# A change to a kernel

A Trainium2 kernel in raw Bass for eight cores. Each change is traced through the code before it is run; then its result is given, and at the end why.

## The inputs

From the reference program:

~~~python
kernel_name = 'mk_seq_postln_d1_jaxref_1024_5d4c30'
~~~

The reference program's inputs, by name, type and shape, before any split over the cores:

~~~text
L0_attn_hidden_states: float32 [16, 2048, 1024]
L0_attn_ln1_g: float32 [1024]
L0_attn_ln1_b: float32 [1024]
L0_attn_wq: float32 [1024, 1024]
L0_attn_bq: float32 [1024]
L0_attn_wk: float32 [1024, 1024]
L0_attn_bk: float32 [1024]
L0_attn_wv: float32 [1024, 1024]
L0_attn_bv: float32 [1024]
L0_attn_wproj: float32 [1024, 1024]
L0_attn_bproj: float32 [1024]
L0_attn_ln2_g: float32 [1024]
L0_attn_ln2_b: float32 [1024]
L0_attn_w1: float32 [1024, 4096]
L0_attn_b1: float32 [4096]
L0_attn_w2: float32 [4096, 1024]
L0_attn_b2: float32 [1024]
L0_ffn_router_w: float32 [8, 1024]
L0_ffn_Wg: float32 [8, 2816, 1024]
L0_ffn_Wu: float32 [8, 2816, 1024]
L0_ffn_Wd: float32 [8, 1024, 2816]
~~~

## The kernel

This version passes the check below. Parts that the changes do not touch are left out, as marked.

~~~python
import numpy as np
import ml_dtypes
from contextlib import ExitStack
import concourse.bass as bass
import concourse.mybir as mybir
from concourse.bass_utils import run_bass_kernel_spmd
from concourse.bass import IndirectOffsetOnAxis
from concourse.alu_op_type import AluOpType as ALU
F32 = mybir.dt.float32
BF16 = mybir.dt.bfloat16
I32 = mybir.dt.int32
U32 = mybir.dt.uint32
AF = mybir.ActivationFunctionType
AX = mybir.AxisListType
HID = 1024
HD = 64
EPS = 1e-5
E_EXP = 8
I_MOE = 2816
I_FFN = 4096
KB = 1024
TB = 128
SKIP = float(1 << 22)
NW1, NW2 = 4, 2
NWC = NW1 + NW2
def windows_for(S):
    return [(max(0, i - 128), min(S, i + 384)) for i in range(0, S, 256)]
def alpha_table(S):
    wins = windows_for(S)
    nw = len(wins)
    al = np.arange(256, dtype=np.float64) / 255.0
    row = np.zeros(512 * nw, dtype=np.float64)
    for w, (start, end) in enumerate(wins):
        L = end - start
        ov = 0 if w == 0 else 256
# ... lines 36 to 43 left out
    row = np.concatenate([row[0:1024], row[512 * (nw - 1):]])
    out = np.broadcast_to(row.astype(np.float32), (128, 1536))
    return np.ascontiguousarray(out.astype(ml_dtypes.bfloat16))
def build_program(S=2048, NSEQ=2):
    nc = bass.Bass("TRN2", target_bir_lowering=False)
    NT = S // 128
    NFB = NSEQ * S // 512
    wins = windows_for(S)
    NW = len(wins)
    NTOK = NSEQ * S
    NTA = NTOK // 128
    NBLK = 2 * NTOK // TB + E_EXP - 1
    INFO_ROWS = E_EXP * NTOK + NBLK * TB
# ... lines 57 to 62 left out
    wq = din("wq", [HID, HID], F32)
# ... lines 64 to 73 left out
    d_alpha = din("c_alpha", [128, 1536], BF16)
    d_sel = din("c_sel", [128, 32 * 128], BF16)
    d_ln1 = din("c_ln1", [128, 16], F32)
    d_ln2 = din("c_ln2", [128, 16], F32)
    d_bv = din("c_bv", [128, HID], F32)
# ... lines 79 to 98 left out
    with ctx:
        base = (nc.sbuf_base + 31) // 32 * 32
        def place(name, shape, dtype, offset):
            return nc.alloc_sbuf_tensor_at(name, list(shape), dtype, offset=base + offset)
        def sem(name):
            return ctx.enter_context(nc.semaphore(name))
        PB = 200 * KB
        ident = place("ident", [128, 128], BF16, PB)
        ones = place("ones", [128, 128], BF16, PB + 256)
# ... lines 108 to 111 left out
        spot = {"at": PB + 960}
        def small(name, width, dtype):
            at = spot["at"]
            spot["at"] = at + (width * (2 if dtype is BF16 else 4) + 31) // 32 * 32
            return place(name, [128, width], dtype, at)
        c_ln1 = small("c_ln1", 16, F32)
        mx = small("mx", 48, F32)
        nm = [small(f"nm{b}", 128, BF16) for b in range(2)]
# ... lines 120 to 141 left out
        rowi = [small(f"rowi{b}", 8, I32) for b in range(2)]
        info_o = [small(f"info_o{b}", 32, I32) for b in range(2)]
        info_g = [small(f"info_g{b}", 4, I32) for b in range(4)]
# ... lines 145 to 159 left out
        wbs = small("wbs", 72, F32)
        wbd = small("wbd", 72, F32)
        vidx = small("vidx", 72, I32)
        W1 = 32 * KB
        xnT = place("xnT", [128, 8 * S], BF16, 0)
# ... lines 165 to 184 stand in the diff
        c_bproj = place("bproj", [128, HID], F32, W1 + 20 * KB)
        c_b2c = place("b2c", [128, HID], F32, W1 + 24 * KB)
        c_pb2 = place("pb2", [128, HID], F32, W1 + 28 * KB)
        xbA = [place(f"xbA{b}", [128, HID], F32, W1 + 32 * KB + b * 4 * KB) for b in range(2)]
        w1s = place("w1s", [128, 8 * I_FFN], BF16, 0)
        w2s = place("w2s", [128, 32 * HID], BF16, 64 * KB)
        h1T = place("h1T", [128, 32 * 512], BF16, 128 * KB)
        xn2T = place("xn2T", [128, 8 * 512], BF16, 160 * KB)
        xn2 = [place(f"xn2{b}", [128, HID], BF16, 168 * KB + b * 2 * KB) for b in range(2)]
        o_in = [place(f"o_in{b}", [128, HID], BF16, 172 * KB + b * 2 * KB) for b in range(4)]
        rt = [place(f"rt{b}", [128, HID], F32, 180 * KB + b * 4 * KB) for b in range(3)]
        x1b = [place(f"x1b{b}", [128, HID], BF16, 192 * KB + b * 2 * KB) for b in range(2)]
        x1T = [place(f"x1T{b}", [128, HID], BF16, 196 * KB + b * 2 * KB) for b in range(2)]
        wup = [place(f"wup{c}", [128, 11264], BF16, c * 22 * KB) for c in range(NW1)]
        wdn = [place(f"wdn{c}", [128, 11264], BF16, (88 + c * 22) * KB) for c in range(NW2)]
        xgt = [place(f"xgt{b}", [128, HID], BF16, 132 * KB + b * 2 * KB) for b in range(2)]
        xgT = [place(f"xgT{b}", [128, HID], BF16, 136 * KB + b * 2 * KB) for b in range(2)]
# ... lines 202 to 204 left out
        rg = [place(f"rg{b}", [128, HID], F32, 156 * KB + b * 4 * KB) for b in range(2)]
        outb = [place(f"outb{b}", [128, HID], F32, 164 * KB + b * 4 * KB) for b in range(2)]
        widx = place("widx", [128, NBLK * NWC], I32, 172 * KB)
# ... lines 208 to 210 left out
        pp = [ctx.enter_context(nc.psum_tensor(f"pp{i}", [128, 1024], F32)) for i in range(4)]
        psb = [pp[i // 2][:, 512 * (i % 2):512 * (i % 2) + 512] for i in range(8)]
        pbT = psb[7].bitcast(BF16)
        pbX = [psb[6].bitcast(BF16), pbT]
        pbL = psb[3].bitcast(BF16)
# ... lines 216 to 221 left out
        s_bv = sem("bv_in")
# ... lines 223 to 227 left out
        s_e0 = sem("ln1_transpose_out")
        s_w = [sem(f"w_in{b}") for b in range(2)]
        s_qkmm = sem("qkv_mm")
        s_qkev = sem("qk_out")
        s_vev = sem("v_out")
        s_mxm = sem("row_scores_mm")
        s_mxr = sem("row_max")
        s_nm = sem("row_max_tile")
        s_mtr = sem("row_max_transposed")
        s_mte = sem("row_max_out")
        s_ac = sem("att_const_in")
# ... lines 239 to 245 stand in the diff
        s_xu = [sem(f"xu_in{b}") for b in range(2)]
        s_pmm = sem("proj_mm")
        s_pev = sem("proj_out")
        s_pst = [sem(f"proj_stored{b}") for b in range(2)]
        s_w1 = [sem(f"w1_in{c}") for c in range(8)]
# ... lines 251 to 298 left out
        def stage_end(eng, who):
            n = stages["n"].get(who, 0) + 1
            stages["n"][who] = n
            eng.drain().then_inc(s_stage, 1)
            eng.wait_ge(s_stage, 5 * n)
# ... lines 304 to 316 stand in the diff
                                 (c_b1, d_b1), (c_tri, d_tri), (c_iota, d_iota), (c_ln2, d_ln2), (c_ln1, d_ln1)):
                    sp.dma_start(out=dst[:], in_=src).then_inc(s_const, 16)
            for tt in range(NT):
                n = s * NT + tt
# ... lines 321 to 331 stand in the diff
                b = n % 2
                v.wait_ge(*x_in(n))
                for h in range(2):
                    v.bn_stats(bst1[:, 6 * h:6 * h + 6], x0t[n % 3][:, 512 * h:512 * h + 512])
                v.drain()
                v.bn_aggr(mv1[b][:], bst1[:])
                v.drain()
                v.tensor_scalar(var1[b][:], mv1[b][:, 1:2], EPS, None, ALU.add).then_inc(s_var1, 1)
            def norm(tt):
                n = s * NT + tt
                b = n % 2
                v.wait_ge(s_rs1, n + 1)
                if n >= 2:
                    v.wait_ge(s_t0, n - 1)
                v.tensor_scalar(xn1[b][:], x0t[n % 3][:], mv1[b][:, 0:1], rs1[b][:],
                                ALU.subtract, ALU.mult).then_inc(s_xn1, 1)
# ... lines 348 to 354 stand in the diff
                    return
                for part in range(0 if j else 1, 3 if j < NKV - 1 else 2):
# ... lines 357 to 383 stand in the diff
                for b in range(2):
                    v.memset(nm[b][:], 0.0)
            stats(0)
            for tt in range(4):
# ... lines 388 to 394 stand in the diff
                    stats(4 * tb + 4 + i // 4)
                if tb < 3 and i % 4 == 2:
# ... lines 397 to 406 stand in the diff
                n = s * NT + tt
                a.wait_ge(s_t0, n + 1)
                for kk in range(8):
                    lo = S * kk + 128 * tt
                    i = a.activation(xnT[:, lo:lo + 128], pbL[:, 128 * kk:128 * kk + 128], AF.Identity,
                                     bias=c_ln1[:, 8 + kk:9 + kk], scale=c_ln1[:, kk:kk + 1])
                i.then_inc(s_e0, 1)
            def row_max_out(t):
                n = s * NT + t
                a.wait_ge(s_mtr, n + 1)
                a.activation(mT[:, 128 * t:128 * t + 128], pbL[:, 0:128], AF.Copy).then_inc(s_mte, 1)
            if s == 0:
                a.wait_ge(s_zero, 1)
                a.dma_start(out=info_hbm.rearrange("(p n) f -> p (n f)", p=128), in_=skipt[:]).then_inc(s_zst, 16)
# ... lines 421 to 423 left out
            for G in range(96):
                tb, i = G // 16, G % 16
                if G < 64:
                    dst, bias = (qT, c_bq) if i < 8 else (kT, c_bk)
                    j = i % 8
                    a.wait_ge(s_qkmm, s * 96 + G + 1)
                    a.activation(dst[:, S * j + 512 * tb:S * j + 512 * tb + 512], psb[G % 3], AF.Identity,
# ... lines 431 to 492 stand in the diff
            if s == 0:
                t.wait_ge(s_const, 16 * 9)
            for tt in range(4):
                ln1_rows(tt)
            for G in range(96):
                tb, i, pk = G // 16, G % 16, G % 3
                if i == 0 and tb < 4:
                    t.wait_ge(s_e0, s * NT + 4 * tb + 4)
                if G == 0:
                    t.wait_ge(s_w[0], 16 * (2 * s + 1))
                if G == 8:
                    t.wait_ge(s_w[1], 16 * (s + 1))
                if G == 64:
                    t.wait_ge(s_w[0], 16 * (2 * s + 2))
                if G >= 67:
# ... lines 508 to 516 stand in the diff
                        m = t.matmul(psb[pk], wb[:, 1024 * kk + 128 * j:1024 * kk + 128 * j + 128],
                                     xnT[:, S * kk + 512 * tb:S * kk + 512 * tb + 512],
                                     start=(kk == 0), stop=(kk == 7))
                    else:
                        tt, ob = (G - 64) // 2, G % 2
                        m = t.matmul(psb[pk], xnT[:, S * kk + 128 * tt:S * kk + 128 * tt + 128],
                                     wbuf[0][:, 1024 * kk + 512 * ob:1024 * kk + 512 * ob + 512],
# ... lines 524 to 537 stand in the diff
        tiles_to = np.concatenate([[0], np.cumsum([ktiles[w] for w, hp in units])]).astype(int).tolist()
        NS = tiles_to[-1]
        def sp_att(sp, s):
            pass
        w_up2, wub2, w_dn2, wdb2 = (w.rearrange("r (a c) -> (r a) c", c=512).rearrange("(q a) c -> q (a c)", a=4)
                                    for w in (w_up, wub_hbm, w_dn, wdb_hbm))
        NCU, NCD = E_EXP * NW1 * 11 // 2, E_EXP * NW2 * 11 // 2
        w12 = [(w1b_hbm.rearrange("r (a c) -> (r a) c", c=2048), w1.rearrange("r (a c) -> (r a) c", c=2048)),
# ... lines 546 to 553 stand in the diff
                g.wait_ge(s_cv[i % 4], 16 * (i // 4))
            if i < NCF:
                (dst, src), r = w12[i // 16], 128 * (i % 16)
            elif i < NCF + NCU:
                dst, src, r = wub2, w_up2, 128 * (i - NCF)
            else:
                dst, src, r = wdb2, w_dn2, 128 * (i - NCF - NCU)
            g.dma_start(out=dst[r:r + 128, :], in_=src[r:r + 128, :]).then_inc(s_cv[i % 4], 16)
        def pool_att(g, s):
            g.dma_start(out=wbufP[:].rearrange("p (kk o) -> p kk o", kk=8),
# ... lines 564 to 570 stand in the diff
                L, c0, n = end - start, S * hp + start, s * NS + tiles_to[u] + kt
                dst = pp[n % 2]
                if n >= 2:
                    t.wait_ge(s_ex, n - 1)
                for r in range(2):
                    k = 128 * (16 * (w % 2) + 2 * hp + r)
                    t.matmul(dst[:, 512 * r:512 * r + L], c_sel[64 * r:64 * r + 64, k:k + 128],
                             mT[64 * r:64 * r + 64, start:end], start=True, stop=False)
                for r in range(2):
# ... lines 580 to 585 stand in the diff
                L, n = end - start, s * NU + u
                if kt == 0 and n >= 2:
# ... lines 588 to 613 stand in the diff
                n = s * NU + u
                b = n % 2
                if step == 0:
# ... lines 617 to 624 stand in the diff
            for u, (w, hp) in enumerate(units):
                L, n = wins[w][1] - wins[w][0], s * NU + u
                for kt in range(ktiles[w]):
                    m = s * NS + tiles_to[u] + kt
                    if kt == 0 and n >= 2:
                        a.wait_ge(s_av, n - 1)
                    a.wait_ge(s_sc, m + 1)
                    a.activation(ex[n % 2][kt][:].rearrange("p (r q) -> p r q", r=2)[:, :, 0:L],
                                 pp[m % 2][:].rearrange("p (r q) -> p r q", r=2)[:, :, 0:L], AF.Exp,
# ... lines 634 to 645 stand in the diff
                v.wait_ge(s_wr, n + 1)
# ... lines 647 to 662 stand in the diff
            for tt in range(NT):
                b, n = tt % 2, s * NT + tt
                sp.wait_ge(s_pev, 2 * n + 2)
                sp.dma_start(out=base_hbm[128 * n:128 * n + 128, :], in_=base_t[b][:]).then_inc(s_pst[b], 16)
                sp.dma_start(out=o_hbm[128 * n:128 * n + 128, :], in_=o_bf[b][:]).then_inc(s_pst[b], 16)
            for b in range(2):
                sp.wait_ge(s_pst[b], 32 * (s + 1) * NT // 2)
        def act_proj(a, s):
            for tt in range(NT):
                if tt >= 2:
                    a.wait_ge(s_pev, s * 2 * NT + 2 * (tt - 1))
                a.dma_start(out=x0t2[tt % 2][:], in_=x[s, 128 * tt:128 * tt + 128, :]).then_inc(s_xu[tt % 2], 16)
        def dve_proj(v, s):
            v.wait_ge(s_pc, 32 * (s + 1))
            v.tensor_add(c_pb2[:], c_bproj[:], c_b2c[:])
# ... lines 678 to 685 stand in the diff
                    pk = (g + 1) % 2
                    lo, hi = 512 * ob, 512 * ob + 512
                    v.wait_ge(s_pmm, s * 2 * NT + g + 1)
                    if ob == 0 and s * NT + tt >= 2:
                        v.wait_ge(s_pst[b], 32 * (s * NT // 2 + tt // 2))
# ... lines 691 to 696 stand in the diff
                tt, ob, pk = g // 2, g % 2, (g + 1) % 2
                if g >= 2:
                    t.wait_ge(s_pev, s * 2 * NT + g - 1)
                for kk in range(8):
                    i = t.matmul(psb[pk][:], ctxT[:, S * kk + 128 * tt:S * kk + 128 * tt + 128],
                                 wbufP[:, 1024 * kk + 512 * ob:1024 * kk + 512 * ob + 512],
                                 start=(kk == 0), stop=(kk == 7))
                i.then_inc(s_pmm, 1)
        def sp_ffn(sp):
            def o_rows(k):
                for ti in range(4):
                    n = 4 * k + ti
                    if k:
                        sp.wait_ge(s_xn, n - 3)
                    sp.dma_start(out=o_in[ti][:], in_=o_hbm[128 * n:128 * n + 128, :]).then_inc(s_oin[ti], 16)
            def base_rows(n):
                if n >= 3:
                    sp.wait_ge(s_rst[n % 3], 16 * (n // 3))
                    sp.wait_ge(s_x1b, n - 2)
                sp.dma_start(out=rt[n % 3][:], in_=base_hbm[128 * n:128 * n + 128, :]).then_inc(s_bs[n % 3], 16)
# ... lines 717 to 719 left out
            for k in range(NFB):
                if k + 1 < NFB:
                    o_rows(k + 1)
                for ti in range(4):
                    n = 4 * k + ti
                    sp.wait_ge(s_x1, n + 1)
                    sp.dma_start(out=r_hbm[128 * n:128 * n + 128, :], in_=rt[n % 3][:]).then_inc(s_rst[n % 3], 16)
                    sp.wait_ge(s_x1b, n + 1)
                    sp.dma_start(out=xb_hbm[128 * n:128 * n + 128, :], in_=x1b[n % 2][:]).then_inc(s_xst[n % 2], 16)
                    if n + 3 < NTA:
                        base_rows(n + 3)
            for b in range(3):
                sp.wait_ge(s_rst[b], 16 * ((NTA + 2 - b) // 3))
            for b in range(2):
                sp.wait_ge(s_xst[b], 16 * NTA // 2)
        def act_ffn(a):
# ... lines 736 to 744 left out
            for k in range(NFB):
                for ii in range(32):
                    a.wait_ge(s_f1, 32 * k + ii + 1)
                    a.activation(h1T[:, 512 * ii:512 * ii + 512], psb[(40 * k + ii) % 4][:], AF.Gelu,
# ... lines 749 to 755 left out
        pbY = psb[6][:].bitcast(BF16)
        def pe_ffn(t):
            def ln2_rows(n):
# ... lines 759 to 761 left out
                for j in range(8):
                    i = t.transpose(pbT[:, 128 * j:128 * j + 128], xn2[n % 2][:, 128 * j:128 * j + 128], ident[:])
# ... lines 764 to 779 left out
            def rank(k):
# ... lines 781 to 784 left out
                t.matmul(psb[4][:, 32:64], ones[:], maskb[:], start=True, stop=True).then_inc(s_rk, 1)
# ... lines 786 to 829 left out
        def dve_ffn(v):
            def stats2(k):
# ... lines 832 to 839 left out
                v.tensor_scalar(var2[:], mv2[:].rearrange("p (t f) -> p t f", f=2)[:, :, 1], EPS, None,
                                ALU.add).then_inc(s_var2, 1)
            def norm2(n):
# ... lines 843 to 846 left out
                v.tensor_scalar(xn2[n % 2][:], o_in[ti][:], mv2[:, 2 * ti:2 * ti + 1], rs2[:, ti:ti + 1],
                                ALU.subtract, ALU.mult).then_inc(s_xn, 1)
# ... lines 849 to 855 left out
            def ffn_out(k, gi):
# ... lines 857 to 861 left out
                v.tensor_tensor(ap, psb[(40 * k + 32 + gi) % 4][:], ap, ALU.add).then_inc(s_f2ev, 1)
                v.drain()
                v.bn_stats(bst[:, 6 * h:6 * h + 6], ap)
            def ln3(n):
# ... lines 866 to 869 left out
                v.tensor_scalar(var_e[b][:], mv[b][:, 1:2], EPS, None, ALU.add).then_inc(s_var3, 1)
                v.wait_ge(s_rs3, n + 1)
                v.tensor_scalar(rt[n % 3][:], rt[n % 3][:], mv[b][:, 0:1], rst[b][:],
                                ALU.subtract, ALU.mult).then_inc(s_x1, 1)
# ... lines 874 to 882 left out
            def route(k):
# ... lines 884 to 889 left out
                v.tensor_copy(lg4[:], psb[5][:, 0:32]).then_inc(s_lgc, 1)
# ... lines 891 to 908 left out
                v.tensor_tensor(maskb[:].rearrange("p (t e) -> p t e", t=4), ohv[:, :, 0, :], ohv[:, :, 1, :],
                                ALU.add).then_inc(s_rmk, 1)
# ... lines 911 to 923 left out
                for ti in range(4):
                    dst = bases[:, 8 * ti + 8:8 * ti + 16] if ti < 3 else base8[:]
# ... lines 926 to 1048 left out
        def pool_moe(g, bc_info, bc_wu, bc_wd, bc_tok):
# ... lines 1050 to 1053 left out
            def down_in(b, c):
                at = NWC * b + NW1 + c
# ... lines 1056 to 1121 left out
        def pe_moe(t):
# ... lines 1123 to 1140 left out
            for b in range(NBLK):
                xT = xgT[b % 2]
                t.wait_ge(s_te, 7 * b if b else 1)
                for c in range(NG):
# ... lines 1145 to 1147 left out
                    for kk in range(8):
                        piece, at = (8 * c + kk) // NU8, (8 * c + kk) % NU8
# ... lines 1150 to 1175 left out
        def act_moe(a):
            def x_rows(b):
                m = 7 * b - 1 if b else 0
                a.wait_ge(s_xtr, b + 1)
                a.activation(xgT[b % 2][:], pbX[m % 2], AF.Copy).then_inc(s_te, 1)
            def h_rows(b, j):
# ... lines 1182 to 1184 left out
                a.activation(hT[:, 512 * j:512 * j + w], pbX[m % 2][:, 0:w], AF.Copy).then_inc(s_te, 1)
# ... lines 1186 to 1201 left out
        def dve_moe(v):
            def finish(b):
                v.wait_ge(s_rstd, b + 1)
                if b >= 2:
                    v.wait_ge(s_ysc[b % 2], 16 * (b // 2))
                v.tensor_scalar(outb[b % 2][:], rg[b % 2][:], mv[b % 2][:, 0:1], rst[b % 2][:],
                                ALU.subtract, ALU.mult).then_inc(s_ob, 1)
            for b in range(NBLK):
                for j in range(6):
# ... lines 1211 to 1214 left out
                    ups = psb[(NG * b + 2 * j + 1) % 4][:, 0:512] if j < 5 else psb[(NG * b + 10) % 4][:, 256:512]
                    v.wait_ge(s_silu, n + 1)
                    v.wait_ge(s_p1, NG * b + min(2 * j + 2, NG))
                    v.tensor_tensor(h_tm[:, 512 * j:512 * j + w], silu_t[n % 2][:, 0:w], ups,
                                    ALU.mult).then_inc(s_h, 1)
                v.wait_ge(s_rg[b % 2], 16 * (b // 2 + 1))
                for half in range(2):
                    ap = rg[b % 2][:, 512 * half:512 * half + 512]
                    v.wait_ge(s_dn, 2 * b + half + 1)
                    v.scalar_tensor_tensor(ap, psb[4 + half][:], info_g[b % 4][:, 3:4].bitcast(F32), ap,
                                           ALU.mult, ALU.add).then_inc(s_dev, 1)
# ... lines 1226 to 1230 left out
                v.tensor_scalar(var_e[b % 2][:], mv[b % 2][:, 1:2], EPS, None, ALU.add).then_inc(s_var, 1)
            finish(NBLK - 1)
        block = ctx.enter_context(nc.Block())
        @block.tensor
        def pe_program(t):
            with nc.allow_low_precision(reason="bf16 operands per problem tolerance"):
                for s in range(NSEQ):
# ... lines 1238 to 1247 left out
        def act_program(a):
            with nc.allow_low_precision(reason="bf16 operands per problem tolerance"):
                for s in range(NSEQ):
# ... lines 1251 to 1260 left out
        def dve_program(v):
            with nc.allow_low_precision(reason="bf16 operands per problem tolerance"):
                for s in range(NSEQ):
# ... lines 1264 to 1274 left out
        def pool_program(g):
            bc_info = g.to_reg(INFO_ROWS - 1)
            bc_wu = g.to_reg(E_EXP * NW1 * 128 - 1)
            bc_wd = g.to_reg(E_EXP * NW2 * 128 - 1)
            bc_tok = g.to_reg(NTOK - 1)
            for s in range(NSEQ):
                pool_qkv(g, s)
# ... lines 1282 to 1287 stand in the diff
            pool_moe(g, bc_info, bc_wu, bc_wd, bc_tok)
        @block.sync
        def sp_program(sp):
            for s in range(NSEQ):
                sp_qkv(sp, s)
                stage_end(sp, "sp")
                sp_att(sp, s)
                stage_end(sp, "sp")
                sp_proj(sp, s)
                stage_end(sp, "sp")
            sp_ffn(sp)
            stage_end(sp, "sp")
# ... lines 1300 to 1306 left out
def iota_table(ntok):
# ... lines 1308 to 1314 left out
    t[:, 152:216] = np.tril(np.ones((8, 8), np.float32)).reshape(1, 64)
# ... lines 1316 to 1333 left out
def _prep_inputs(kw, shard_x, w_up, w_dn):
    bf = ml_dtypes.bfloat16
    rep = lambda a: np.ascontiguousarray(
        np.broadcast_to(np.asarray(a, np.float32), (128, a.shape[-1])))
    S = shard_x.shape[1]
    m = {
        "x": np.ascontiguousarray(shard_x, dtype=np.float32),
        "wq": np.ascontiguousarray(kw["L0_attn_wq"], np.float32),
# ... lines 1342 to 1350 left out
        "c_ones": np.ones((128, 128), dtype=np.float32).astype(bf),
        "c_alpha": alpha_table(S),
        "c_sel": sel_table(),
# ... lines 1354 to 1370 left out
def kernel(**kw):
    x_full = np.asarray(kw["L0_attn_hidden_states"], np.float32)
    B, S, _ = x_full.shape
# ... lines 1374 to 1380 left out
~~~

## The check

Each version is built for the chip and then run in the instruction-level simulator with its race detector on. The run must end, and the outputs must be finite and agree with the reference within bounds. A version can fail by a data race, a semaphore race, a deadlock, NaN or inf, wrong values, a read of memory that it has not written, or a refusal by the build. The simulator fills memory that was never written with NaN and refuses most reads of bytes that still belong to an earlier tile.

## Change 1, to the kernel above

~~~diff
--- before.py
+++ after.py
@@ -165,20 +165,20 @@
         ctxT = place("ctx", [128, 8 * S], BF16, 0)
         qT = place("qT", [128, 8 * S], BF16, W1)
         kT = place("kT", [128, 8 * S], BF16, W1 + 32 * KB)
-        v_aug = place("v_aug", [128, NT * 1536], BF16, 96 * KB)
-        wbuf = [place(f"wbuf{b}", [128, 8 * 1024], BF16, 144 * KB + b * 16 * KB) for b in range(2)]
-        skipt = place("skipt", [128, INFO_ROWS * 4 // 128], I32, 144 * KB)
-        x0t = [place(f"x0t{b}", [128, HID], F32, 176 * KB + b * 4 * KB) for b in range(3)]
-        xn1 = [place(f"xn1{b}", [128, HID], BF16, 188 * KB + b * 2 * KB) for b in range(2)]
-        c_bv = place("bv", [128, HID], F32, 192 * KB)
-        mT = place("mT", [128, S], BF16, 196 * KB)
-        ex = [[place(f"ex{b}{kt}", [128, 1024], BF16, (144 + 8 * b + 2 * kt) * KB) for kt in range(4)]
+        v_tm = place("v_tm", [128, NT * 1024], BF16, 96 * KB)
+        wbuf = [place(f"wbuf{b}", [128, 8 * 1024], BF16, 128 * KB + b * 16 * KB) for b in range(2)]
+        skipt = place("skipt", [128, INFO_ROWS * 4 // 128], I32, 128 * KB)
+        ex = [[place(f"ex{b}{kt}", [128, 1024], BF16, (128 + 8 * b + 2 * kt) * KB) for kt in range(4)]
               for b in range(2)]
-        c_sel = place("sel_row", [128, 32 * 128], BF16, 160 * KB)
-        c_alpha = place("alpha", [128, 1536], BF16, 168 * KB)
-        tmp256 = [place(f"tmp{b}", [128, 256], BF16, 171 * KB + b * 512) for b in range(2)]
-        rec = [place(f"rec{b}", [128, 512], F32, 172 * KB + b * 2 * KB) for b in range(2)]
-        wbufP = place("wbufP", [128, 8 * 1024], BF16, 176 * KB)
+        wbufP = place("wbufP", [128, 8 * 1024], BF16, 144 * KB)
+        x0t = [place(f"x0t{b}", [128, HID], F32, 160 * KB + b * 4 * KB) for b in range(3)]
+        xn1 = [place(f"xn1{b}", [128, HID], BF16, 172 * KB + b * 2 * KB) for b in range(2)]
+        c_bv = place("bv", [128, HID], F32, 176 * KB)
+        mT = place("mT", [128, S], BF16, 180 * KB)
+        c_sel = place("sel_row", [128, 32 * 128], BF16, 184 * KB)
+        c_alpha = place("alpha", [128, 1536], BF16, 192 * KB)
+        tmp256 = [place(f"tmp{b}", [128, 256], BF16, 195 * KB + b * 512) for b in range(2)]
+        rec = [place(f"rec{b}", [128, 512], F32, 196 * KB + b * 2 * KB) for b in range(2)]
         base_t = [place(f"base{b}", [128, HID], F32, W1 + b * 4 * KB) for b in range(2)]
         o_bf = [place(f"obf{b}", [128, HID], BF16, W1 + 8 * KB + b * 2 * KB) for b in range(2)]
         x0t2 = [place(f"x0u{b}", [128, HID], F32, W1 + 12 * KB + b * 4 * KB) for b in range(2)]
@@ -239,7 +239,9 @@
         s_sc = sem("score_mm")
         s_ex = sem("exp_out")
         s_av = sem("value_mm")
+        s_ln = sem("den_read")
         s_wr = sem("den_inverse")
+        s_xa = sem("x_plus_bproj")
         s_ctx = sem("ctx_read")
         s_wp = sem("wproj_in")
         s_pc = sem("proj_const_in")
@@ -304,13 +306,11 @@
         def key_block(j):
             return max(0, 256 * j - 128), min(S, 256 * j + 128)
         NKV = S // 256 + 1
-        NF = 16 * NT
+        TQ = 9
+        NPQ = 8 * TQ
+        NFS = 2 * NPQ + 24 * (NT - 1 - TQ) + 16
         def x_in(n):
             return s_x0[n % 3], 16 * (n // 3 + 1)
-        def fills(G):
-            if G < 32:
-                return (0, 0) if G < 16 else (G - 16, G - 15)
-            return min(NF, 16 + 4 * (G - 32)), min(NF, 20 + 4 * (G - 32))
         def sp_qkv(sp, s):
             if s == 0:
                 for dst, src in ((ident, d_ident), (ones, d_ones), (c_bq, d_bq), (c_bk, d_bk),
@@ -321,11 +321,23 @@
                 if n >= 3:
                     sp.wait_ge(s_xn1, n - 2)
                 sp.dma_start(out=x0t[n % 3][:], in_=x[s, 128 * tt:128 * tt + 128, :]).then_inc(s_x0[n % 3], 16)
-                if tt == 3:
-                    sp.dma_start(out=c_bv[:], in_=d_bv).then_inc(s_bv, 16)
-            sp.wait_ge(s_qkmm, s * 96 + 64)
-            sp.dma_start(out=c_sel[:], in_=d_sel).then_inc(s_ac, 16)
-            sp.dma_start(out=c_alpha[:], in_=d_alpha).then_inc(s_ac, 16)
+            if s == 0:
+                sp.dma_start(out=c_bv[:], in_=d_bv).then_inc(s_bv, 16)
+                sp.dma_start(out=c_sel[:], in_=d_sel).then_inc(s_ac, 16)
+                sp.dma_start(out=c_alpha[:], in_=d_alpha).then_inc(s_ac, 16)
+        def row_max_tile(v, s, t):
+            n, j = s * NT + t, (t + 1) // 2
+            parts = mx[:].rearrange("p (h b) -> p h b", b=3)
+            dst = nm[n % 2][:].rearrange("p (r a h) -> p r a h", r=2, a=4)
+            if n >= 2:
+                v.wait_ge(s_mtr, n - 1)
+            v.drain()
+            for part in range(0 if j else 1, 2 if j < NKV - 1 else 1):
+                i = v.tensor_tensor(dst[:, :, (j - 1 + part) % 2, :],
+                                    parts[:, :, part].unsqueeze(1).broadcast_to([128, 2, 16]),
+                                    parts[:, :, part + 1].unsqueeze(1).broadcast_to([128, 2, 16]), ALU.max)
+            i.then_inc(s_nm, 1)
+            v.drain()
         def dve_qkv(v, s):
             def stats(tt):
                 n = s * NT + tt
@@ -348,7 +360,7 @@
             def row_max(f):
                 t, h = f // 16, f % 16
                 j = (t + 1) // 2
-                v.wait_ge(s_mxm, s * NF + f + 1)
+                v.wait_ge(s_mxm, s * NFS + f + 1)
                 if 2 <= j <= NKV - 3:
                     v.tensor_reduce(mx[:, 3 * h:3 * h + 3], pp[2 + f % 2][:, 0:768].rearrange("p (b k) -> p b k", b=3),
                                     AX.X, ALU.max).then_inc(s_mxr, 1)
@@ -357,27 +369,11 @@
                     lo, hi = (e - (256 * j - 384) for e in key_block(j - 1 + part))
                     i = v.tensor_reduce(mx[:, 3 * h + part:3 * h + part + 1], pp[2 + f % 2][:, lo:hi], AX.X, ALU.max)
                 i.then_inc(s_mxr, 1)
-            def row_max_tile(t):
-                n, j = s * NT + t, (t + 1) // 2
-                parts = mx[:].rearrange("p (h b) -> p h b", b=3)
-                dst = nm[n % 2][:].rearrange("p (r a h) -> p r a h", r=2, a=4)
-                if n >= 2:
-                    v.wait_ge(s_mtr, n - 1)
-                v.drain()
-                for part in range(0 if j else 1, 2 if j < NKV - 1 else 1):
-                    i = v.tensor_tensor(dst[:, :, (j - 1 + part) % 2, :],
-                                        parts[:, :, part].unsqueeze(1).broadcast_to([128, 2, 16]),
-                                        parts[:, :, part + 1].unsqueeze(1).broadcast_to([128, 2, 16]), ALU.max)
-                i.then_inc(s_nm, 1)
-                v.drain()
             def v_out(g):
                 tt, ob = g // 2, g % 2
-                dst = v_aug[:, 1536 * tt + 768 * ob:1536 * tt + 768 * ob + 768]
                 v.wait_ge(s_qkmm, s * 96 + 64 + g + 1)
-                v.tensor_tensor(dst.rearrange("p (h a d) -> p h a d", h=4, a=3)[:, :, 0:3:2, :],
-                                psb[(64 + g) % 3].rearrange("p (h a d) -> p h a d", h=4, a=2),
-                                c_bv[:, 512 * ob:512 * ob + 512].rearrange("p (h a d) -> p h a d", h=4, a=2),
-                                ALU.add).then_inc(s_vev, 1)
+                v.tensor_tensor(v_tm[:, 1024 * tt + 512 * ob:1024 * tt + 512 * ob + 512], psb[(64 + g) % 3],
+                                c_bv[:, 512 * ob:512 * ob + 512], ALU.add).then_inc(s_vev, 1)
             if s == 0:
                 v.memset(half_neg[:], -0.5)
                 v.memset(skipt[:], int(SKIP)).then_inc(s_zero, 1)
@@ -388,7 +384,7 @@
                 if tt < 3:
                     stats(tt + 1)
                 norm(tt)
-            v.wait_ge(s_bv, 16 * (s + 1))
+            v.wait_ge(s_bv, 16)
             for G in range(96):
                 tb, i = G // 16, G % 16
                 if tb < 3 and i % 4 == 0:
@@ -397,10 +393,12 @@
                     norm(4 * tb + 4 + i // 4)
                 if G > 64:
                     v_out(G - 65)
-                for f in range(*fills(G)):
-                    row_max(f)
-                    if f % 16 == 15:
-                        row_max_tile(f // 16)
+                if G >= 24:
+                    P = G - 24
+                    row_max(2 * P)
+                    row_max(2 * P + 1)
+                    if P % 8 == 7:
+                        row_max_tile(v, s, P // 8)
             v_out(31)
         def act_qkv(a, s):
             def ln1_out(tt):
@@ -431,62 +429,56 @@
                                  bias=bias[:, j:j + 1]).then_inc(s_qkev, 1)
                 if tb < 3 and i % 4 == 3:
                     ln1_out(4 * tb + 4 + i // 4)
-                if G >= 34 and G % 4 == 2 and (G - 34) // 4 < NT - 1:
-                    row_max_out((G - 34) // 4)
-            row_max_out(NT - 1)
+                if G >= 35 and G % 8 == 3:
+                    row_max_out((G - 35) // 8)
+            row_max_out(TQ - 1)
         def pool_qkv(g, s):
+            def w_in(b, src):
+                g.dma_start(out=wbuf[b][:].rearrange("p (kk o) -> p kk o", kk=8),
+                            in_=src.rearrange("(kk p) o -> p kk o", p=128)).then_inc(s_w[b], 16)
             if s == 0:
                 g.dma_start(out=c_rt[:].rearrange("p (kk e) -> p kk e", kk=8),
                             in_=router_t.rearrange("(kk p) e -> p kk e", p=128)).then_inc(s_rt, 16)
                 g.wait_ge(s_zst, 16)
-            def w_in(b, src):
-                g.dma_start(out=wbuf[b][:].rearrange("p (kk o) -> p kk o", kk=8),
-                            in_=src.rearrange("(kk p) o -> p kk o", p=128)).then_inc(s_w[b], 16)
-            w_in(0, wq)
+            if s == 0:
+                w_in(0, wq)
             w_in(1, wk)
-            c = s * (NCQ + NCA)
             for tt in range(NT):
                 n = s * NT + tt
                 g.wait_ge(s_var1, n + 1)
                 g.tensor_tensor(rs1[n % 2][:], var1[n % 2][:], half_neg[:, 0:1], ALU.pow).then_inc(s_rs1, 1)
-                if s == 0 and tt == 3:
-                    g.memset(v_aug[:].rearrange("p (h a d) -> p h a d", a=3, d=64)[:, :, 1, :], 1.0)
-                if tt >= 4:
-                    for i in range(3):
-                        convert(g, c + 3 * (tt - 4) + i)
             g.wait_ge(s_qkmm, s * 96 + 56)
             w_in(0, wv)
-            for i in range(3 * (NT - 4), NCQ):
-                convert(g, c + i)
+            for i in range(NCQ):
+                convert(g, s * (NCQ + NCA) + i)
         def pe_qkv(t, s):
             def ln1_rows(tt):
                 n = s * NT + tt
                 t.wait_ge(s_xn1, n + 1)
                 if n:
                     t.wait_ge(s_e0, n)
-                if s * NT + max(0, tt - 11):
-                    t.wait_ge(s_mte, s * NT + max(0, tt - 11))
+                if tt >= 12:
+                    t.wait_ge(s_mte, s * NT + (tt - 10) // 2)
                 for j in range(8):
                     i = t.transpose(pbL[:, 128 * j:128 * j + 128], xn1[n % 2][:, 128 * j:128 * j + 128], ident[:])
                 i.then_inc(s_t0, 1)
-            def row_scores(f):
-                tt, h = f // 16, f % 16
-                j, r, c0, dst = (tt + 1) // 2, 64 * (h % 2), S * (h // 2), pp[2 + f % 2]
-                n = s * NF + f
-                if n >= 2:
-                    t.wait_ge(s_mxr, n - 1)
+            def row_scores(P):
+                tt, c0 = P // 8, S * (P % 8)
+                j, n = (tt + 1) // 2, s * NFS + 2 * P
+                if P:
+                    t.wait_ge(s_mxr, n)
                 first, at = max(0, 256 * j - 384), 256 * j - 384
-                mid, last = min(S, 256 * j + 128), min(S, 256 * j + 384)
-                i = t.matmul(dst[:, first - at:mid - at], qT[r:r + 64, c0 + 128 * tt:c0 + 128 * tt + 128],
+                mid, last = 256 * j + 128, 256 * j + 384
+                for r in (0, 64):
+                    t.matmul(pp[2 + r // 64][:, first - at:512], qT[r:r + 64, c0 + 128 * tt:c0 + 128 * tt + 128],
                              kT[r:r + 64, c0 + first:c0 + mid], start=True, stop=True)
-                if j < NKV - 1:
-                    i = t.matmul(dst[:, 512:512 + last - mid], qT[r:r + 64, c0 + 128 * tt:c0 + 128 * tt + 128],
-                                 kT[r:r + 64, c0 + mid:c0 + last], start=True, stop=True)
-                i.then_inc(s_mxm, 1)
+                for r in (0, 64):
+                    t.matmul(pp[2 + r // 64][:, 512:768], qT[r:r + 64, c0 + 128 * tt:c0 + 128 * tt + 128],
+                             kT[r:r + 64, c0 + mid:c0 + last], start=True, stop=True).then_inc(s_mxm, 1)
             def row_max_rows(tt):
                 n = s * NT + tt
                 t.wait_ge(s_nm, n + 1)
-                t.wait_ge(s_e0, s * NT + min(NT, tt + 12))
+                t.wait_ge(s_e0, s * NT + min(NT, 2 * tt + 12))
                 if n:
                     t.wait_ge(s_mte, n)
                 t.transpose(pbL[:, 0:128], nm[n % 2][:], ident[:]).then_inc(s_mtr, 1)
@@ -508,9 +500,8 @@
                     t.wait_ge(s_vev, s * 32 + G - 66)
                 elif G >= 3:
                     t.wait_ge(s_qkev, s * 64 + G - 2)
-                f, fend = fills(G)
-                if f < fend and G % 16 == 0:
-                    t.wait_ge(s_qkev, s * 64 + min(64, G))
+                if G in (24, 32, 64):
+                    t.wait_ge(s_qkev, s * 64 + G // 24 * 16)
                 for kk in range(8):
                     if G < 64:
                         wb, j = wbuf[i // 8], i % 8
@@ -524,14 +515,13 @@
                                      start=(kk == 0), stop=(kk == 7))
                     if kk == 7:
                         m.then_inc(s_qkmm, 1)
-                    if kk % 2 and f < fend:
-                        if f >= 16 and f % 16 == 8:
-                            row_max_rows(f // 16 - 1)
-                        row_scores(f)
-                        f += 1
+                    if kk == 3 and G >= 24:
+                        if G >= 35 and G % 8 == 3:
+                            row_max_rows((G - 35) // 8)
+                        row_scores(G - 24)
                 if tb < 3 and i % 4 == 3:
                     ln1_rows(4 * tb + 4 + i // 4)
-            row_max_rows(NT - 1)
+            row_max_rows(TQ - 1)
         units = [(w, hp) for w in range(NW) for hp in range(8)]
         NU = len(units)
         ktiles = [(end - start) // 128 for start, end in wins]
@@ -546,8 +536,8 @@
                (w2b_hbm.rearrange("(q a) c -> q (a c)", a=2), w2.rearrange("(q a) c -> q (a c)", a=2))]
         NCF = 32
         NCV = NCF + NCU + NCD
-        NCF3 = 3
-        NCQ = 46
+        NCF3 = 4
+        NCQ = 24
         NCA = (NCV - NCF3 * NTA) // NSEQ - NCQ
         def convert(g, i):
             if i >= 4:
@@ -564,7 +554,43 @@
                         in_=wproj.rearrange("(kk p) o -> p kk o", p=128)).then_inc(s_wp, 16)
             for i in range(NCA):
                 convert(g, s * (NCQ + NCA) + NCQ + i)
+        NSL = 25 * (NT - 1 - TQ) + 17
+        def first_slot(u):
+            return min(NSL, 3 * u if u < 8 else 4 * u - 8 if u < 24 else 3 * u + 16)
+        def slot(u, kt):
+            i = first_slot(u) + kt
+            if i >= first_slot(u + 1):
+                return None
+            t = min(NT - 1, TQ + i // 25)
+            k = i - 25 * (t - TQ)
+            if k == (24 if t < NT - 1 else 16):
+                return t, 8, 0
+            return (t, k // 3, k % 3) if t < NT - 1 else (t, k // 2, k % 2)
+        def slot_fills(t, hp, step):
+            return 2 * NPQ + 24 * (t - TQ) + (3 if t < NT - 1 else 2) * hp + step
+        pbF = psb[7]
         def pe_att(t, s):
+            def row_slot(tt, hp, step):
+                n = s * NT + tt
+                if hp == 8:
+                    t.wait_ge(s_nm, n + 1)
+                    t.transpose(pbF.bitcast(BF16)[:, 0:128], nm[n % 2][:], ident[:]).then_inc(s_mtr, 1)
+                    return
+                j, c0 = (tt + 1) // 2, S * hp
+                at, mid = 256 * j - 384, min(S, 256 * j + 128)
+                t.wait_ge(s_mxr, s * NFS + slot_fills(tt, hp, step))
+                if hp == 0 and step == 0:
+                    t.wait_ge(s_mte, n)
+                if step < 2:
+                    r = 64 * step
+                    i = t.matmul(pbF[:, 0:mid - at], qT[r:r + 64, c0 + 128 * tt:c0 + 128 * tt + 128],
+                                 kT[r:r + 64, c0 + at:c0 + mid], start=True, stop=True)
+                else:
+                    last = min(S, mid + 256)
+                    for r in (0, 64):
+                        i = t.matmul(pbF[:, 4 * r:4 * r + last - mid], qT[r:r + 64, c0 + 128 * tt:c0 + 128 * tt + 128],
+                                     kT[r:r + 64, c0 + mid:c0 + last], start=True, stop=True)
+                i.then_inc(s_mxm, 1)
             def scores(u, kt):
                 w, hp = units[u]
                 start, end = wins[w]
@@ -580,6 +606,8 @@
                     i = t.matmul(dst[:, 512 * r:512 * r + L], kT[64 * r:64 * r + 64, c0 + 128 * kt:c0 + 128 * kt + 128],
                                  qT[64 * r:64 * r + 64, c0:c0 + L], start=False, stop=True)
                 i.then_inc(s_sc, 1)
+                if slot(u, kt):
+                    row_slot(*slot(u, kt))
             def values(u, kt):
                 w, hp = units[u]
                 start, end = wins[w]
@@ -588,26 +616,44 @@
                     t.wait_ge(s_ctx, n - 1)
                 t.wait_ge(s_ex, s * NS + tiles_to[u] + kt + 1)
                 for r in range(2):
-                    at = 1536 * (start // 128 + kt) + 192 * hp + 64 * r
-                    i = t.matmul(pp[2 + n % 2][:, 512 * r:512 * r + L], v_aug[:, at:at + 128],
-                                 ex[n % 2][kt][:, 512 * r:512 * r + L], start=(kt == 0), stop=(kt == ktiles[w] - 1))
+                    at = 1024 * (start // 128 + kt) + 128 * hp + 64 * r
+                    t.matmul(psb[4 + n % 2][64 * r:64 * r + 64, 0:L], v_tm[:, at:at + 64],
+                             ex[n % 2][kt][:, 512 * r:512 * r + L], start=(kt == 0), stop=(kt == ktiles[w] - 1),
+                             tile_position=(0, 64 * r))
+            def sums(u, kt):
+                w, hp = units[u]
+                L, n = wins[w][1] - wins[w][0], s * NU + u
+                if kt == 0 and n:
+                    t.wait_ge(s_ln, n)
+                for r in range(2):
+                    i = t.matmul(psb[6][64 * r:64 * r + 64, 0:L], ones[:, 0:64], ex[n % 2][kt][:, 512 * r:512 * r + L],
+                                 start=(kt == 0), stop=(kt == ktiles[w] - 1), tile_position=(0, 64 * r))
                 if kt == ktiles[w] - 1:
                     i.then_inc(s_av, 1)
-            t.wait_ge(s_ac, 32 * (s + 1))
+            t.wait_ge(s_ac, 32)
             for u, (w, hp) in enumerate(units):
-                before = ktiles[units[u - 1][0]] if u else 0
+                done = ktiles[units[u - 1][0]] if u else 0
+                if hp == 0 and w >= 4:
+                    t.wait_ge(s_mte, s * NT + min(NT, 2 * w + 3))
                 scores(u, 0)
                 scores(u, 1)
-                for kt in range(min(2, before)):
+                for kt in range(min(2, done)):
                     values(u - 1, kt)
-                for kt in range(2, ktiles[w]):
-                    scores(u, kt)
-                    if kt < before:
-                        values(u - 1, kt)
-                for kt in range(ktiles[w], before):
-                    values(u - 1, kt)
+                scores(u, 2)
+                for kt in range(min(2, done)):
+                    sums(u - 1, kt)
+                if done > 2:
+                    values(u - 1, 2)
+                if ktiles[w] > 3:
+                    scores(u, 3)
+                if done > 2:
+                    sums(u - 1, 2)
+                if done > 3:
+                    values(u - 1, 3)
+                    sums(u - 1, 3)
             for kt in range(ktiles[units[-1][0]]):
                 values(NU - 1, kt)
+                sums(NU - 1, kt)
         def act_att(a, s):
             def inverse(u, step):
                 L = wins[units[u][0]][1] - wins[units[u][0]][0]
@@ -617,8 +663,7 @@
                     a.wait_ge(s_av, n + 1)
                     if n >= 2:
                         a.wait_ge(s_ctx, n - 1)
-                    a.activation(rec[b][0:64, 0:L], pp[2 + b][64:128, 0:L], AF.Ln)
-                    a.activation(rec[b][64:128, 0:L], pp[2 + b][0:64, 512:512 + L], AF.Ln)
+                    a.activation(rec[b][:, 0:L], psb[6][:, 0:L], AF.Ln).then_inc(s_ln, 1)
                 else:
                     a.drain()
                     a.activation(rec[b][:, 0:L], rec[b][:, 0:L], AF.Exp, scale=-1.0).then_inc(s_wr, 1)
@@ -634,12 +679,37 @@
                                  scale=scale).then_inc(s_ex, 1)
                     if u >= 2 and kt < 2:
                         inverse(u - 2, kt)
+                    row = slot(u, kt)
+                    if row and row[1] == 8:
+                        a.wait_ge(s_mtr, s * NT + row[0] + 1)
+                        a.activation(mT[:, 128 * row[0]:128 * row[0] + 128], pbF.bitcast(BF16)[:, 0:128],
+                                     AF.Copy).then_inc(s_mte, 1)
             for u in (NU - 2, NU - 1):
                 inverse(u, 0)
                 inverse(u, 1)
         def dve_att(v, s):
-            v.wait_ge(s_ac, 32 * (s + 1))
-            for u, (w, hp) in enumerate(units):
+            def row_max(t, hp, step):
+                if hp == 8:
+                    return
+                j = (t + 1) // 2
+                heads = mx[:].rearrange("p (h b) -> p h b", b=3)
+                v.wait_ge(s_mxm, s * NFS + slot_fills(t, hp, step) + 1)
+                if step < 2:
+                    h, w = 2 * hp + step, min(S, 256 * j + 128) - 256 * j + 128
+                    if w == 256:
+                        i = v.tensor_reduce(heads[:, h, 0:2], pbF.rearrange("p (b k) -> p b k", b=2), AX.X, ALU.max)
+                    else:
+                        v.tensor_reduce(mx[:, 3 * h:3 * h + 1], pbF[:, 0:256], AX.X, ALU.max)
+                        i = v.tensor_reduce(mx[:, 3 * h + 1:3 * h + 2], pbF[:, 256:256 + w], AX.X, ALU.max)
+                else:
+                    w = min(S, 256 * j + 384) - 256 * j - 128
+                    i = v.tensor_reduce(heads[:, 2 * hp:2 * hp + 2, 2],
+                                        pbF.rearrange("p (b k) -> p b k", b=2)[:, :, 0:w], AX.X, ALU.max)
+                i.then_inc(s_mxr, 1)
+                if hp == 7 and step == (2 if t < NT - 1 else 1):
+                    row_max_tile(v, s, t)
+            def finish(u):
+                w, hp = units[u]
                 start, end = wins[w]
                 L, ov, n = end - start, 0 if w == 0 else 256, s * NU + u
                 b, al, cc = n % 2, 512 * (0 if w == 0 else 1 if w < NW - 1 else 2), S * hp + start
@@ -647,16 +717,21 @@
                 v.tensor_tensor(rec[b][:, 0:L], rec[b][:, 0:L], c_alpha[:, al:al + L], ALU.mult)
                 v.drain()
                 if w:
-                    for r in (0, 64):
-                        v.tensor_tensor(tmp256[b][r:r + 64, :], pp[2 + b][r:r + 64, 8 * r:8 * r + 256],
-                                        rec[b][r:r + 64, 0:256], ALU.mult)
-                for r in (0, 64):
-                    i = v.tensor_tensor(ctxT[r:r + 64, cc + ov:cc + L], pp[2 + b][r:r + 64, 8 * r + ov:8 * r + L],
-                                        rec[b][r:r + 64, ov:L], ALU.mult)
-                i.then_inc(s_ctx, 1)
+                    v.tensor_tensor(tmp256[b][:], psb[4 + b][:, 0:256], rec[b][:, 0:256], ALU.mult)
+                v.tensor_tensor(ctxT[:, cc + ov:cc + L], psb[4 + b][:, ov:L], rec[b][:, ov:L],
+                                ALU.mult).then_inc(s_ctx, 1)
                 if w:
                     v.drain()
                     v.tensor_tensor(ctxT[:, cc:cc + 256], ctxT[:, cc:cc + 256], tmp256[b][:], ALU.add)
+            v.wait_ge(s_ac, 32)
+            for u, (w, hp) in enumerate(units):
+                for kt in range(ktiles[w]):
+                    if slot(u, kt):
+                        row_max(*slot(u, kt))
+                    if kt == 1 and u >= 2:
+                        finish(u - 2)
+            finish(NU - 2)
+            finish(NU - 1)
         def sp_proj(sp, s):
             sp.dma_start(out=c_bproj[:], in_=d_bproj).then_inc(s_pc, 16)
             sp.dma_start(out=c_b2c[:], in_=d_b2).then_inc(s_pc, 16)
@@ -678,8 +753,7 @@
             for tt in range(NT):
                 b = tt % 2
                 v.wait_ge(s_xu[b], 16 * (s * NT // 2 + tt // 2 + 1))
-                v.tensor_add(xbA[b][:], x0t2[b][:], c_bproj[:])
-                v.drain()
+                v.wait_ge(s_xa, s * NT + tt + 1)
                 v.scalar_tensor_tensor(x0t2[b][:], x0t2[b][:], 2.0, c_pb2[:], ALU.mult, ALU.add)
                 for ob in range(2):
                     g = 2 * tt + ob
@@ -691,6 +765,17 @@
                     v.drain()
                     v.tensor_tensor(base_t[b][:, lo:hi], psb[pk][:], x0t2[b][:, lo:hi], ALU.add)
                     v.tensor_tensor(o_bf[b][:, lo:hi], psb[pk][:], xbA[b][:, lo:hi], ALU.add).then_inc(s_pev, 1)
+        def pool_proj(g, s):
+            if s + 1 < NSEQ:
+                g.dma_start(out=wbuf[0][:].rearrange("p (kk o) -> p kk o", kk=8),
+                            in_=wq.rearrange("(kk p) o -> p kk o", p=128)).then_inc(s_w[0], 16)
+            g.wait_ge(s_pc, 32 * (s + 1))
+            for tt in range(NT):
+                b = tt % 2
+                g.wait_ge(s_xu[b], 16 * (s * NT // 2 + tt // 2 + 1))
+                if tt >= 2:
+                    g.wait_ge(s_pev, s * 2 * NT + 2 * (tt - 1))
+                g.tensor_tensor(xbA[b][:], x0t2[b][:], c_bproj[:], ALU.add).then_inc(s_xa, 1)
         def pe_proj(t, s):
             t.wait_ge(s_wp, 16 * (s + 1))
             for g in range(2 * NT):
@@ -1282,6 +1367,7 @@
                 stage_end(g, "pool")
                 pool_att(g, s)
                 stage_end(g, "pool")
+                pool_proj(g, s)
                 stage_end(g, "pool")
             pool_ffn(g, bc_info)
             stage_end(g, "pool")
~~~

### Trace

1. The diff, in order.
 - Layout: `v_aug` (ones columns) becomes `v_tm` at 96 KB; `wbuf`, `skipt`, `ex`, `wbufP`, `x0t`, `xn1`, `c_bv`, `mT`, `c_sel`, `c_alpha`, `tmp256` and `rec` move.
 - Semaphores: `s_ln` and `s_xa` are added.
 - Constants: `TQ`, `NPQ` and `NFS` replace `NF` and `fills`.
 - `sp_qkv`: the loads of `c_bv`, `c_sel` and `c_alpha` move behind the tile loop, for s == 0 only.
 - `row_max_tile` is hoisted; `v_out` is rewritten; the DVE waits on `s_bv` for 16.
 - qkv: row scores run for 9 tiles only, from G = 24; ACT and PE counts change.
 - `pool_qkv`: wq is loaded only at s == 0; the `v_aug` memset is dropped and the converts follow the loop. `NCF3` and `NCQ` change.
 - Attention: the remaining row-max tiles go through bank 7, values go to banks 4 and 5 in column tiles, and sums go to bank 6.
 - Projection: `xbA` is made on Pool by `pool_proj`, which also prefetches wq.

2. Layout. `v_tm` is 16*1024*2 = 32 KB, 96–128. `wbuf` covers 128–160, `ex` 128–144, `wbufP` 144–160, `x0t` 160–172, `xn1` 172–176, `c_bv` 176–180, `mT` 180–184, `c_sel` 184–192, `c_alpha` 192–195, `tmp256` 195–196, `rec` 196–200. Nothing reaches `PB` = 200 KB. `skipt` is 1308*4 = 5232 bytes over `wbuf[0]`, and Pool holds wq behind `g.wait_ge(s_zst, 16)`. `ex` and `wbufP` take over `wbuf` only after `stage_end`. `base_t` to `xbA` sit at 32–72 KB, so `c_bv`, `c_sel` and `c_alpha` survive into s = 1. Closed.

3. Is the single load of `c_bv` early enough for its waiter? SP, s = 0, per tile:
 `if n >= 3: sp.wait_ge(s_xn1, n - 2)`, then the load of `x0t[n % 3]`.
 The old `if tt == 3:` branch issued `c_bv` inside this loop. The new `if s == 0:` has the indent of the `for`, so `c_bv` is issued only after tile 15. SP trips: n = 0, 1, 2 have no wait; n = 3 needs 1; n = 6 needs 4; n = 7 needs 5; n = 15 needs 13.

4. DVE side. `stats(0)`, then `for tt in range(4)` runs `norm(0)` to `norm(3)`. Only `norm` raises `s_xn1`, by `ALU.subtract, ALU.mult).then_inc(s_xn1, 1)`. After the four trips `s_xn1` = 4. The next line, before `for G in range(96)`, is `v.wait_ge(s_bv, 16)`. `norm(4)` comes only inside the G loop, from `norm(4 * tb + 4 + i // 4)`.
 So the DVE needs `s_bv` = 16 before its fifth `s_xn1`, while SP needs that fifth before it loads tile 7, long before it reaches `c_bv`. SP stops at n = 7 with `s_xn1` = 4. The only printed increment of `s_bv` is the moved DMA.

5. Can anything break that cycle? `norm(0..3)` need `s_rs1`, from Pool after `s_var1`, and `s_t0` from PE's transposes; all of these arrive. PE then runs G = 0..3 and calls `ln1_rows(4)`, which waits for `s_xn1` >= 5, so PE stops too. ACT stops behind PE. Pool waits in its loop for the next `s_var1`, which the DVE would raise. No engine raises `s_bv` or `s_xn1`, so all five stand still. The cycle does not depend on timing.

6. Remaining places, briefly. qkv row scores: P runs 0..71 and f runs 0..143, hence tiles 0..8. The wait `s_mxr` >= s*304 + 2P covers both reduces of the previous pair. Here the row tiles at r = 0 and r = 64 write banks 4 and 6, then 5 and 7, which differ.

7. Attention slots. `NFS` = 144 + 24*6 + 16 = 304. Tiles 9..14 have 24 row fills each and tile 15 has 16, so the fills end at 304. In step 2 of `row_slot` the r = 0 and r = 64 matmuls write `pbF[:, 0:256]` and `pbF[:, 256:512]`, one bank, from two row tiles with no wait between. The Trainium skill's PSUM page says different row tiles may not access one bank at the same time and that software must order them. This is an open hazard, though it is reached only in attention.

8. Values and sums. The two column tiles write partitions 0–63 and 64–127 of one bank, which the PSUM page allows. `s_ln` >= n protects bank 6 from the next unit's sums; `s_ctx` >= n-1 protects banks 4 and 5. The Ln reads bank 6 after `s_av`, which is attached to the last sum matmul. ACT reads PSUM and writes SBUF, which is legal. Closed.

9. Projection. Pool reads `x0t2` after `s_xu`, and the DVE overwrites `x0t2` only after `s_xa` >= s*16 + tt + 1. `xbA[b]` is rewritten after `s_pev` >= s*32 + 2*(tt-1), both halves of tile tt-2. Pool touches SBUF only. The wq prefetch gives `s_w[0]` loads 1, 2 at s = 0 and 3, 4 at s = 1, matching PE's 16*(2s+1) and 16*(2s+2). Closed.

10. Converts. NCV = 32 + 176 + 88 = 296; NCA = (296 - 128)/2 - 24 = 60; 2*84 + 4*32 = 296. The use of `NCF3` in the FFN stage is left out, so it is not judged.

11. Ranking. The cycle of steps 3 to 5 is met in the first stage of the first sequence, at SP's eighth tile, on every schedule. The row-tile bank hazard of step 7 lies behind it and cannot be reached. No printed operand looks illegal to the builder. The forecast is a hang in qkv at s = 0, with the DVE on `v.wait_ge(s_bv, 16)` and SP on `sp.wait_ge(s_xn1, 5)`.

Verdict before the run: it deadlocks (chance of passing: 2 in 100).

### Result

The version deadlocked.

~~~text
DeadlockException: Deadlock detected!
simulate(): machine quiescent with 5 timeline(s) still parked — deadlock:
  Core 0: DVE waits for SP, SP waits for DVE.
  Core 0: DVE is stuck at I-34532 (EventSemaphore, just before kernel.py:347): bv_in (Sem109) is 0 and must be >= 16. SP I-44476 (DMACopy, kernel.py:325) would add 16, but comes 18 instructions after I-44458, where SP is stuck.
  Core 0: SP is stuck at I-44458 (EventSemaphore, just before kernel.py:323): ln1_normed (Sem115) is 4 and must be >= 5. DVE I-34542 (TensorScalarPtr, kernel.py:358) would add 1, but comes 10 instructions after I-34532, where DVE is stuck; 27 more instructions would add to it.
  Core 0: ACT is stuck at I-29312 (EventSemaphore, just before kernel.py:409): ln1_transposed (Sem116) is 4 and must be >= 5. PE I-274 (Matmult, kernel.py:463) would add 1, but comes 9 instructions after I-265, where PE is stuck; 27 more instructions would add to it.
  Core 0: PL is stuck at I-41823 (EventSemaphore, just before kernel.py:449): ln1_var (Sem113) is 4 and must be >= 5. DVE I-34539 (TensorScalarPtr, kernel.py:351) would add 1, but comes 7 instructions after I-34532, where DVE is stuck; 27 more instructions would add to it.
  Core 0: PE is stuck at I-265 (EventSemaphore, just before kernel.py:463): ln1_normed (Sem115) is 4 and must be >= 5. DVE I-34542 (TensorScalarPtr, kernel.py:358) would add 1, but comes 10 instructions after I-34532, where DVE is stuck; 27 more instructions would add to it.
~~~

## Trying a fix

Steps 3 to 5 found it: `bv_in` 0 of 16, `ln1_normed` 4 of 5. `c_bv` must be issued before tile 7. A second cycle waits behind: at G = 35 `ln1_out(12)` precedes `row_max_out(0)`, whose `s_mte` `ln1_rows(12)` needs. Step 7's bank hazard needs a drain.

~~~diff
--- before.py
+++ after.py
@@ -322,6 +322,7 @@
                     sp.wait_ge(s_xn1, n - 2)
                 sp.dma_start(out=x0t[n % 3][:], in_=x[s, 128 * tt:128 * tt + 128, :]).then_inc(s_x0[n % 3], 16)
+                if s == 0 and tt == 3:
+                    sp.dma_start(out=c_bv[:], in_=d_bv).then_inc(s_bv, 16)
             if s == 0:
-                sp.dma_start(out=c_bv[:], in_=d_bv).then_inc(s_bv, 16)
                 sp.dma_start(out=c_sel[:], in_=d_sel).then_inc(s_ac, 16)
                 sp.dma_start(out=c_alpha[:], in_=d_alpha).then_inc(s_ac, 16)
@@ -428,8 +429,8 @@
                     a.activation(dst[:, S * j + 512 * tb:S * j + 512 * tb + 512], psb[G % 3], AF.Identity,
                                  bias=bias[:, j:j + 1]).then_inc(s_qkev, 1)
+                if G >= 35 and G % 8 == 3:
+                    row_max_out((G - 35) // 8)
                 if tb < 3 and i % 4 == 3:
                     ln1_out(4 * tb + 4 + i // 4)
-                if G >= 35 and G % 8 == 3:
-                    row_max_out((G - 35) // 8)
             row_max_out(TQ - 1)
         def pool_qkv(g, s):
@@ -589,4 +590,6 @@
                     last = min(S, mid + 256)
                     for r in (0, 64):
+                        if r:
+                            t.drain()
                         i = t.matmul(pbF[:, 4 * r:4 * r + last - mid], qT[r:r + 64, c0 + 128 * tt:c0 + 128 * tt + 128],
                                      kT[r:r + 64, c0 + mid:c0 + last], start=True, stop=True)
~~~

SP issues `c_bv` after tile 3, once, before its wait for a fifth `s_xn1`, so the DVE passes. ACT then reads `pbL` in the order PE fills it: `row_max_out(0)`, then `ln1_out(12)` and `ln1_out(13)`. The drain puts the two row tiles of bank 7 in turn. No count or space changes. The risk is in the attention slots and in left-out lines, such as the FFN converts under `NCF3`; recounting the printed slots finds no cycle. Chance of passing: 77 in 100.

The patched version failed with a data race.

~~~text
RaceCondition: Single-core race (core 0)
READ(pb2_145) without proper synchronization with prior op WRITE(pb2_145) which is DVE instruction #787, but this READ is only synchronized with DVE instructions through #786.
Prior Instruction I-36023 : DVE TensorTensor out=[dt.float32@pb2_145_set:[[1024, 128], [1, 1024]]] in=[dt.float32@bproj_143_set:[[1024, 128], [1, 1024]], dt.float32@b2c_144_set:[[1024, 128], [1, 1024]]] op=AluOpType.add 
Current Instruction I-36026 : DVE TensorScalarPtr out=[dt.float32@x0u0_141_set:[[1024, 128], [1, 1024]]] in=[dt.float32@x0u0_141_set:[[1024, 128], [1, 1024]], 2, dt.float32@pb2_145_set:[[1024, 128], [1, 1024]]] op0=AluOpType.mult reverse0=False op1=AluOpType.add reverse1=False apply_transpose=False is_tensor_scalar_addr=False is_scalar_tensor_tensor=True is_tensor_tensor_scan=False negate_second_output=False 
~~~

### A second try, on top of the first

The run got past the deadlocks and through the first attention stage; another fault that they hid now shows, in `dve_proj`. The DVE writes `pb2` by `v.tensor_add(c_pb2[:], c_bproj[:], c_b2c[:])`, its instruction 787. The `scalar_tensor_tensor` on `x0t2[0]` reads `c_pb2`, synchronized only through 786. The kernel before the change ran the `xbA` add and a `v.drain()` between the two. The change moved that add to Pool and deleted the drain with it. `v.wait_ge(s_xa, s * NT + tt + 1)` waits for Pool only, and Pool never waits for the `c_pb2` add, so nothing completes that write. A drain straight after the add, once per sequence, supplies this order for all tiles. Inside the loop it would repeat without need: `x0t2` already has a drain before its reads in the `ob` loop, and `xbA` has `s_xa`.

~~~diff
--- before.py
+++ after.py
@@ -754,4 +754,5 @@
             v.wait_ge(s_pc, 32 * (s + 1))
             v.tensor_add(c_pb2[:], c_bproj[:], c_b2c[:])
+            v.drain()
             for tt in range(NT):
                 b = tt % 2
~~~

The drain completes the only write of `c_pb2` in a sequence before its first read, and it changes no semaphore count or placement. In the loop, Pool reads `x0t2` before the DVE rewrites it, by `s_xa`, and the reload waits on `s_pev`. The second sequence repeats stages that ran, with `s_w[0]` at 48 and 64 as PE expects. What remains is the rest of projection and the left-out FFN and expert stages, where `NCF3` = 4 is used. Chance of passing: 85 in 100.

The patched version passed the check.

The run confirms that the patched version builds, ends and gives right values without a reported race; it was not run on a chip. Both orders and the `c_pb2` drain cure their faults. The PE drain waits for all earlier PE work; no run tested it or the swap alone. "Pool never waits for the `c_pb2` add" is false from tile 2 on: `g.wait_ge(s_pev, ...)` follows it.

## Why change 1 failed

A queue that waits in order cannot reach the DMA another queue needs before it can satisfy that wait. This comes from the code. Before the change the branch `if tt == 3:` protected the load: SP reached it having waited only for `s_xn1` >= 1, which `norm(0)` gives.

The race in projection turns on another rule. Program order on the DVE does not complete a write before the next instruction reads it; the Trainium skill's VectorE page says that a read after a write on the same engine needs more than the pipeline's own flush. The per-tile drain after the `xbA` add used to stand between the `c_pb2` add and its first reader. For tile 0, `s_xu` and `s_xa` come from other engines that have not waited for that add, so they do not replace the drain.

A chip would hang as well on the first fault (not run): the waits are real semaphore waits, and the Trainium skill's page on debugging hangs lists unsatisfiable semaphore waits as a cause.

The trace in hindsight. The forecast was right. Steps 3 to 5 decided it, and their counts hold.

Step 9 ends "Closed", which is false: with the old per-tile `v.drain()` gone, nothing ordered `v.tensor_add(c_pb2[:], ...)` before its first reader. The second run showed this race, and the patched version adds the drain.

Step 6 missed a second cycle: at G = 35 `ln1_rows(12)` needs `s_mte` >= 1, while ACT runs `ln1_out(12)`, needing `s_t0` >= 13, before `row_max_out(0)`. The patched version swaps the two.

Step 7's row-tile hazard is real by the skill page; the patched version puts a drain between the two matmuls. Its ranges hold for tiles 9 to 12 only: for tiles 13 and 14 `last - mid` is 128, so the two matmuls write `pbF[:, 0:128]` and `pbF[:, 256:384]`, still in one bank. The first run reached none of these three. Step 10's sum holds from the printed lines; only the use of `NCF3` in the FFN stage is left out, as that step says.

Step 1 is loose: only the `c_bv` load moves behind the tile loop, while `c_sel` and `c_alpha` already stood there and lose `sp.wait_ge(s_qkmm, s * 96 + 64)`.

To carry over. When a load is moved behind a loop that waits on another engine, count how far that engine gets before it waits for the load. After the first cycle is found, do the same for every pair of waits the change adds or reorders. When an instruction moves to another engine and its drain goes with it, look for every other write that this drain completed.
